# A change to a kernel

A Trainium2 kernel in raw Bass. Each change is traced through the code before it is run; then its result is given, and at the end why.

## The inputs

From the reference program:

~~~python
kernel_name = 'mk_seq_postln_d1_jaxref_r8_f053d9'
~~~

The reference program's inputs, by name, type and shape:

~~~text
L0_attn_q: float32 [4, 512, 128]
L0_attn_Wq: float32 [128, 128]
L0_attn_Wk: float32 [128, 128]
L0_attn_Wv: float32 [128, 128]
L0_attn_Wo: float32 [128, 128]
L0_attn_bo: float32 [128]
L0_ffn_Wqkv: float32 [6, 128, 3072]
L0_ffn_q_scale: float32 [6, 64]
L0_ffn_k_scale: float32 [6, 64]
L0_ffn_Wo: float32 [6, 1024, 128]
L0_ffn_ln_g: float32 [6, 128]
L0_ffn_ln_b: float32 [6, 128]
L0_ffn_W1: float32 [6, 128, 682]
L0_ffn_b1: float32 [6, 682]
L0_ffn_W2: float32 [6, 341, 128]
L0_ffn_b2: float32 [6, 128]
~~~

## The kernel

This version passes the check below. Parts that the changes do not touch are left out, as marked.

~~~python
from contextlib import ExitStack
import math
import numpy as np
import concourse.bass as bass
from concourse import mybir
F32 = mybir.dt.float32
BF16 = mybir.dt.bfloat16
F16 = mybir.dt.float16
U16 = mybir.dt.uint16
ALU = mybir.AluOpType
ACT = mybir.ActivationFunctionType
AX = mybir.AxisListType
P = 128
B, L, C = 4, 512, 128
TPB = L // P
TPL = B * TPB
LN_EPS = 1e-5
XW = L + 8
# ... lines 19 to 21 left out
DEPTH = 6
TILES = DEPTH * TPL
HEADS, DH = 16, 64
INNER = HEADS * DH
PAIRS = HEADS // 2
WIN = 32
WPT = P // WIN
FF = int(C * 4 * 2 / 3)
FCH = -(-FF // P)
BIAS = 2 * FF + FCH * P
FFN_COLS = BIAS + 2 * FCH + 3
STAGED = 3
FOLD_STEPS = 3
GH = 4
GROUPS = HEADS // GH
AG = B * 4
UNITS = DEPTH * B
# ... lines 39 to 45 stand in the diff
    with ExitStack() as ctx:
        def sb(name, shape, dt=F32):
            return ctx.enter_context(nc.sbuf_tensor(name, shape, dt))
        def sem(name):
            return ctx.enter_context(nc.semaphore(name))
        w_sb = sb("a_w", [P, 3 * C])
        wo_sb = sb("a_wo", [P, C])
        bo_sb = sb("a_bo", [P, C])
# ... lines 54 to 74 left out
        total = sb("a_total", [P, TPB, P])
        stats = sb("a_stats", [P, TPB, 6])
        mv = sb("a_mv", [P, TPB, 2])
        rstd = sb("a_rstd", [P, TPB])
# ... lines 79 to 83 left out
        rows_in, loaded = sem("a_rows_in"), sem("a_loaded")
        boot, k_zero, step_ok = sem("a_boot"), sem("a_k_zero"), sem("a_step_ok")
        xT_mm, xT_ok, qkv_mm, qkv_ok, v_ok, splitq_ok, splitk_ok, cut_ok, chain = map(
            sem, ["a_xT_mm", "a_xT_ok", "a_qkv_mm", "a_qkv_ok", "a_v_ok", "a_splitq_ok", "a_splitk_ok", "a_cut_ok",
                  "a_chain"])
        turnq_mm, turnk_mm, qT_ok, kT_ok, p1_mm, max_ok, m_ok, m_mm, mT_ok, mrow_ok = map(
            sem, ["a_turnq_mm", "a_turnk_mm", "a_qT_ok", "a_kT_ok", "a_p1_mm", "a_max_ok", "a_m_ok", "a_m_mm",
                  "a_mT_ok", "a_mrow_ok"])
        sT_mm, exp_ok, o_mm, oT_ok, back_mm, rden_ok, o_ok, oc_mm, oc_ok, y_mm = map(
            sem, ["a_sT_mm", "a_exp_ok", "a_o_mm", "a_oT_ok", "a_back_mm", "a_rden_ok", "a_o_ok", "a_oc_mm", "a_oc_ok",
                  "a_y_mm"])
        sum_ok, res_ok, bn_ok, mv_ok, eps_ok, rstd_ok, x1_ok, x1T_mm, xw_ok = map(
            sem, ["a_sum_ok", "a_res_ok", "a_bn_ok", "a_mv_ok", "a_eps_ok", "a_rstd_ok", "a_x1_ok", "a_x1T_mm",
# ... lines 97 to 100 left out
        def rows(b):
            return x1_tok[:, b * TPB:(b + 1) * TPB, :]
        block = ctx.enter_context(nc.Block())
        @block.sync
        def _(sp):
            sp.dma_start(ident[:], eye).then_inc(rows_in, 16)
            sp.dma_start(x1_tok[:], x.rearrange("b (t p) c -> p (b t) c", p=P)).then_inc(rows_in, 16)
            sp.dma_start(w_sb[:], wqkvT).then_inc(rows_in, 16)
            sp.dma_start(wo_sb[:], woT).then_inc(loaded, 16)
            sp.dma_start(bo_sb[:], bo.broadcast_to([P, C])).then_inc(loaded, 16)
            sp.dma_start(qT[64:AROWS].bitcast(U16), q_const).then_inc(loaded, 16)
            sp.dma_start(kT[64:AROWS].bitcast(U16), k_const).then_inc(loaded, 16)
            sp.dma_start(relu_sb[:].bitcast(U16), relu_const).then_inc(loaded, 16)
            sp.dma_start(slope_sb[:].bitcast(U16), slope_const).then_inc(loaded, 16)
            for to, weights, arrived in first_weights:
                sp.dma_start(to, weights, allow_slow_non_contiguous=True).then_inc(arrived, 16)
            for G in range(AG):
                g = G % 4
                upto(sp, mT_ok, G + 1)
                for piece in range(3):
                    sp.dma_start(qT[48 + piece:49 + piece, 4 * g:4 * g + 4, :], mT[4 * piece:4 * piece + 4, :]
                                 ).then_inc(mrow_ok, 16)
            sp.wait_ge(mrow_ok, AG * 3 * 16)
        @block.tensor
        def _(pe):
# ... lines 126 to 157 left out
            def turn_maxima(G):
# ... lines 159 to 163 left out
                for t in range(TPB):
                    last = pe.matmul(misc[0:12, 0:2, :].bitcast(BF16).rearrange("p a n -> p (a n)")[
                        :, t * P:(t + 1) * P],
                        m_tok[:, t].rearrange("p a h -> p (a h)"), identb[:], start=True, stop=True,
                        is_transpose=True)
# ... lines 169 to 181 left out
            def weigh(G, j):
# ... lines 183 to 186 left out
                for n in range(4):
                    last = pe.matmul(o_bank[32 * n:32 * n + 32, :], v_ext[:, j, 4 * (G % 4) + n, :],
                                     prob[:, j % 2, n, :], start=(j == 0), stop=(j == TPB - 1),
                                     skip_group_check=True)
                last.then_inc(o_mm, 1)
            def turn_back(G):
# ... lines 193 to 200 left out
                for t in range(TPB):
                    last = pe.matmul(misc[:, t, :], oT[:, t * P:(t + 1) * P], ident[:], start=True, stop=True,
                                     is_transpose=True)
                last.then_inc(back_mm, 1)
            def project(b):
                if b:
                    pe.wait_ge(xT_ok, b)
                for t in range(TPB):
                    last = pe.matmul(misc[:, t, :], x1_tok[:, b * TPB + t, :], ident[:], start=True, stop=True,
                                     is_transpose=True)
# ... lines 211 to 298 left out
        def _(act):
            def copy(out, in_):
                return act.activation(out, in_, ACT.Copy)
# ... lines 302 to 348 left out
        def _(pool):
# ... lines 350 to 407 left out
        def _(dve):
# ... lines 409 to 442 left out
            def turned(G, part):
# ... lines 444 to 477 left out
            def shifted(b):
# ... lines 479 to 481 left out
                dve.tensor_copy(x_shift[64:P, b * XW + 1:b * XW + 1 + L], flat[64:P]).then_inc(xw_ok, 1)
# ... lines 483 to 522 left out
            dve.tensor_copy(identb[:], ident[:]).then_inc(boot, 1)
# ... lines 524 to 538 left out
            tail(B - 1)
def value_parts(slot, wqkv, wo, layer):
    raw = slot.rearrange("p h c -> p (h c)")
    to = raw[:, 0:INNER].rearrange("p (q a d) -> p a q d", a=2, d=DH)
    parts = []
    for a in range(2):
        at = 2 * INNER + a * (INNER // 2)
        parts += [(to[:, a], wqkv[layer][:, at:at + INNER // 2].rearrange("p (q d) -> p q d", d=DH))]
    return parts + [(raw[:, INNER:2 * INNER], wo[layer])]
def projection_block(wqk, wqkv, layer, part, half, lo=0, hi=HEADS):
    to = wqk[:, layer % 2, part, half, lo * DH // 2:hi * DH // 2].rearrange("p (h d) -> p h d", d=DH // 2)
    columns = wqkv[layer][:, part * INNER:(part + 1) * INNER].rearrange("p (h g d) -> p g h d", g=2, d=DH // 2)
# ... lines 551 to 557 stand in the diff
            return ctx.enter_context(nc.sbuf_tensor(name, shape, dt))
        def ps(name, shape):
            return ctx.enter_context(nc.psum_tensor(name, shape, F32))
        def sem(name):
            return ctx.enter_context(nc.semaphore(name))
        same_head = sb("same_head", [P, P])
        pick_head = sb("pick_head", [P, GH])
        sq = sb("sq", [P, 2, L])
# ... lines 566 to 568 left out
        rq = sb("rq", [P, 2, TPB * GH])
        rq_sum = sb("rq_sum", [P, TPB * GH])
        log8 = sb("log8", [P, 1])
        pk = sb("pk", [P, 4, L])
        pq = sb("pq", [P, 4, L])
# ... lines 574 to 580 left out
        prob = sb("prob", [P, 2, TPB * GH, 2 * WIN])
        den = sb("den", [P, TPB * GH])
        rden = sb("rden", [P, TPB * GH])
        pT = sb("pT", [P, 2, 2, TPB * GH, WIN])
        zT = sb("zT", [P, 2, WPT, TPB, GH, WIN])
        xk_own = sb("xk_own", [P, 2, TPB, P])
        xk_prev = sb("xk_prev", [P, 2, TPB, P])
        stats = sb("stats", [P, TPB, 6])
# ... lines 589 to 594 stand in the diff
        bank_z = ps("bank_z", [P, WPT, L])
        bank_y = ps("bank_y", [P, L])
        bank_f = ps("bank_f", [P, L])
        const_ok, prev_zero, kpad_zero = map(sem, ["const_ok", "prev_zero", "kpad_zero"])
        k_mm, q_mm, sumk_mm, sumq_mm, s_mm, z_mm, y_mm = map(
            sem, ["k_mm", "q_mm", "sumk_mm", "sumq_mm", "s_mm", "z_mm", "y_mm"])
        xk_mm, xt_mm, xnT_mm, gate_mm, lin_mm, ff_mm = map(
            sem, ["xk_mm", "xt_mm", "xnT_mm", "gate_mm", "lin_mm", "ff_mm"])
        sqk_ok, sqq_ok, lnk_ok, rk_ok, lnq_ok, rq_ok, exp_ok, z01_ok, z23_ok, xk_ok, xnT_ok, gelu_ok = map(
            sem, ["sqk_ok", "sqq_ok", "lnk_ok", "rk_ok", "lnq_ok", "rq_ok", "exp_ok", "z01_ok", "z23_ok", "xk_ok",
                  "xnT_ok", "gelu_ok"])
        sqk0_ok, sqq0_ok, pk2_ok, pq2_ok = map(sem, ["sqk0_ok", "sqq0_ok", "pk2_ok", "pq2_ok"])
        pk_ok, pq_ok, floor_ok, den_ok, rden_ok, pT_ok, mask_ok, max_ok, floorq_ok, lower_ok = map(
            sem, ["pk_ok", "pq_ok", "floor_ok", "den_ok", "rden_ok", "pT_ok", "mask_ok", "max_ok", "floorq_ok", "lower_ok"])
        xa_ok, xf_ok, bn_ok, mv_ok, xn_ok, hid_ok = map(sem, ["xa_ok", "xf_ok", "bn_ok", "mv_ok", "xn_ok", "hid_ok"])
        sumk_ok, sumq_ok, rotk_ok, kfin_ok, qfin_ok, pn_ok, eps_ok, rstd_ok = map(
# ... lines 611 to 616 stand in the diff
                eng.wait_ge(s, (n + 1) * each)
        def quarter(n):
            return 0 <= n < QUARTERS
        def unit_at(s, stage):
            u, left = divmod(s - LAG_FF - stage, GROUPS)
            return u if left == 0 and 0 <= u < UNITS else None
        def rows_at(s):
            u, left = divmod(s - 1, GROUPS)
# ... lines 625 to 630 stand in the diff
            return ff(u, BIAS + k, BIAS + k + 1)
        def cols(u, lo=0, hi=P, shift=0):
            at = (u % B) * XW + shift
            return x_shift[lo:hi, at:at + L]
        def tile_cols(u, t):
            at = (u % B) * XW + t * P
            return x_shift[:, at:at + P]
        wvT = zT[:].rearrange("p a w t h q -> p (a w t h q)")[:, 0:2 * INNER].rearrange("p (l q c) -> p l q c", l=2, c=P)
        def raw_values(layer, p):
            return wvo[layer].rearrange("p h c -> p (h c)")[:, p * P:(p + 1) * P]
        def raw_outputs(layer, p):
            return raw_values(layer, PAIRS + p)
        def half_heads(i, a):
            at = 8 * (i % 2) + a
            return wvo[i // 2][:, at:at + 7:2, :]
        block = ctx.enter_context(nc.Block())
        @block.sync
        def _(sp):
            def load_projection(layer, piece):
                part, half, lo = piece // 4, piece // 2 % 2, piece % 2 * HEADS // 2
                sp.dma_start(*projection_block(wqk_sb, wqkv, layer, part, half, lo, lo + HEADS // 2)
                             ).then_inc(qk_loaded, 16)
            def step(s):
                n = s
                layer, left = divmod(s - 4 - OUTPUT, 16)
                if left == 0 and 0 <= layer < DEPTH - 1:
                    after(sp, xf_ok, B * layer - 1)
                    sp.dma_start(ffn_sb[:, (layer + 1) % 2], ffn[layer + 1]).then_inc(ffn_loaded, 16)
                if quarter(n):
                    after(sp, s_mm, n - 1)
                    for half, ok in ((0, kfin0_ok), (1, kfin_ok)):
                        after(sp, ok, n)
                        for p in range(2):
                            sp.dma_start(kpad[half:P:2, p, WIN:WIN + L],
                                         kfin[64 * p:64 * p + 64, half, :]).then_inc(kpad_in, 16)
                    for half, ok in ((0, qfin0_ok), (1, qfin_ok)):
                        after(sp, ok, n)
                        for p in range(2):
                            sp.dma_start(qpair[half:P:2, p, :],
                                         qfin[64 * p:64 * p + 64, half, :]).then_inc(qpair_in, 16)
                u = rows_at(s)
                if u is not None:
                    after(sp, xk_ok, u)
                    after(sp, z_mm, 4 * (u - 2) + 3)
                    sp.dma_start(xk_prev[WIN:P, u % 2], xk_own[0:P - WIN, u % 2]).then_inc(prev_in, 16)
                    sp.dma_start(xk_prev[0:WIN, u % 2, 1:TPB], xk_own[P - WIN:P, u % 2, 0:TPB - 1]).then_inc(prev_in, 16)
                layer, left = divmod(s, 16)
                if 2 <= left < 10 and layer + 1 < DEPTH:
                    after(sp, q_mm, 16 * layer - 1)
                    load_projection(layer + 1, left - 2)
            for layer in range(STAGED, DEPTH):
                for part in value_parts(wvo[layer], wqkv, wo, layer):
                    sp.dma_start(*part).then_inc(vo_loaded[layer], 16)
            sp.wait_ge(prev_zero, 1)
# ... lines 685 to 690 stand in the diff
                u, g = divmod(n, GROUPS)
                for half in range(2):
                    last = pe.matmul(bank_a[:, half, :],
                                     wqk_sb[:, layer_of(u) % 2, part, half, g * P:(g + 1) * P], cols(u),
                                     start=True, stop=True)
                last.then_inc(mm, 1)
            def weigh_rows(n):
                u = n // GROUPS
                for t in range(TPB):
                    for c, rows in enumerate((xk_prev, xk_own)):
                        for w in range(WPT):
                            at = slice(WIN * w, WIN * w + WIN)
# ... lines 703 to 705 left out
                last.then_inc(z_mm, 1)
            def project_out(n, lo, hi):
                u, g = divmod(n, GROUPS)
                for hh in range(lo, hi):
                    last = pe.matmul(bank_y[:].rearrange("p (t w q) -> p t w q", w=WPT, q=WIN),
# ... lines 711 to 713 left out
                                     skip_group_check=True)
                return last
            def scores(n):
                for t in range(TPB):
                    for p in range(2):
                        for w in range(WPT):
                            for e in range(2):
                                at, rows = t * P + w * WIN, slice(64 * e, 64 * e + 64)
# ... lines 722 to 734 left out
            def fold(i):
# ... lines 736 to 739 left out
                for k in range(PAIRS // 2):
                    for a in range(2):
                        rows = slice(64 * a, 64 * a + 64)
# ... lines 743 to 749 left out
            def turn(out, tiles, mm):
                for t in range(TPB):
                    last = pe.matmul(out[:, t * P:(t + 1) * P], tiles(t), ident[:], start=True, stop=True,
                                     is_transpose=True)
                last.then_inc(mm, 1)
            def step(s):
# ... lines 756 to 794 left out
                if quarter(n):
                    after(pe, sumk_ok, n)
                    after(pe, floorq_ok, c)
                    pe.matmul(bank_f[:], same_head[:], sumk[:], start=True, stop=True).then_inc(sumk_mm, 1)
# ... lines 799 to 823 left out
                if quarter(h):
                    project_out(h, 3, 4).then_inc(y_mm, 1)
# ... lines 826 to 837 left out
                if u_gate is not None:
# ... lines 839 to 844 left out
                    first_half(bank_f, u_gate, 1, 2).then_inc(gate_mm, 1)
                if u_lin is not None:
                    after(pe, gelu_ok, u_lin)
                    first_half(bank_z[:, 2, :], u_lin, 0, 0)
                    first_half(bank_z[:, 3, :], u_lin, 0, 1)
                    after(pe, floor_ok, min(n, QUARTERS - 1))
                    after(pe, floorq_ok, min(c, QUARTERS - 1))
                    first_half(bank_f, u_lin, 0, 2).then_inc(lin_mm, 1)
                if u_out is not None:
                    after(pe, hid_ok, u_out)
                    for j in range(FCH):
                        m = min(P, FF - j * P)
# ... lines 857 to 862 stand in the diff
        def _(act):
            def copy(out, in_):
                return act.activation(out, in_, ACT.Copy)
            def values_turned(i):
                after(act, vturn_mm, i)
                after(act, fold_mm, 2 * (i // 2 - 1) - 1)
                at = slice(4 * (i % 2), 4 * (i % 2) + 4)
                copy(wvT[:, i // 2 % 2, at].rearrange("p q c -> p (q c)"), bank_y[:]).then_inc(wvT_ok, 1)
            def even_heads(i):
                after(act, fold_mm, i)
                copy(half_heads(i, 0), bank_z[:, 2, :].rearrange("p (k c) -> p k c", c=P)).then_inc(even_ok, 1)
            def exponentials(n, lo, hi):
                for i in range(lo, hi):
                    last = act.activation(prob[:, n % 2, i, :], s_in[:, n % 2, i, :], ACT.Exp,
                                          bias=lower[:, n % 2, i:i + 1], scale=rq[:, n % 2, i:i + 1])
                return last
            def step(s):
                n, c, d, e = s, s - 1, s - 2, s - 3
                u_back, u_gelu = unit_at(s, NORM), unit_at(s, LINEAR)
# ... lines 882 to 888 stand in the diff
                    for j, bank in ((2, bank_f), (0, bank_z[:, 2, :]), (1, bank_z[:, 3, :])):
                        m = min(P, FF - j * P)
                        last = act.activation(hid[0:m, j, :], bank[0:m, :], ACT.Gelu, bias=ff_column(u_gelu, FCH + j)[0:m])
                    last.then_inc(gelu_ok, 1)
                    if quarter(n):
                        after(act, k_mm, n)
                        after(act, sumq_ok, n - 1)
                        act.activation(sq[:, 0, :], bank_a[:, 0, :], ACT.Square).then_inc(sqk0_ok, 1)
                    act.preload_act_table_set("natural_log_exp_and_others")
                    if quarter(n):
                        after(act, pk2_ok, n)
                        act.activation(sq[:, 1, :], bank_a[:, 1, :], ACT.Square).then_inc(sqk_ok, 1)
# ... lines 901 to 905 left out
                    if quarter(n):
                        after(act, floor_ok, n)
                        act.activation(rk[:], rk[:], ACT.Ln).then_inc(lnk_ok, 1)
                        after(act, lnk_ok, n)
                        act.activation(rk[:], rk[:], ACT.Exp, scale=-0.5).then_inc(rk_ok, 1)
                    if quarter(d):
                        exponentials(d, 10, 11)
                    if quarter(c):
                        after(act, floorq_ok, c)
                        after(act, lower_ok, c - 2)
                        act.activation(rq[:, c % 2], rq_sum[:], ACT.Ln).then_inc(lnq_ok, 1)
                        after(act, lnq_ok, c)
                        act.activation(rq[:, c % 2], rq[:, c % 2], ACT.Exp, bias=log8[:], scale=-0.5).then_inc(rq_ok, 1)
                    if quarter(n):
                        after(act, q_mm, n)
                        after(act, sumk_ok, n)
                        act.activation(sq[:, 0, :], bank_a[:, 0, :], ACT.Square).then_inc(sqq0_ok, 1)
                    if quarter(e):
# ... lines 924 to 926 left out
                        copy(z[:, 2:4, :], bank_z[:, 2:4, :]).then_inc(z23_ok, 1)
# ... lines 928 to 930 left out
                        copy(z[:, 0:2, :], bank_z[:, 0:2, :]).then_inc(z01_ok, 1)
                    if quarter(n):
                        after(act, pq2_ok, n)
                        act.activation(sq[:, 1, :], bank_a[:, 1, :], ACT.Square).then_inc(sqq_ok, 1)
                    if quarter(d):
                        exponentials(d, 11, 15)
                else:
# ... lines 938 to 942 left out
                    if quarter(n):
                        after(act, k_mm, n)
                        after(act, sumq_ok, n - 1)
                        act.activation(sq[:, 0, :], bank_a[:, 0, :], ACT.Square).then_inc(sqk0_ok, 1)
# ... lines 947 to 950 left out
                    if quarter(n):
                        after(act, pk2_ok, n)
                        act.activation(sq[:, 1, :], bank_a[:, 1, :], ACT.Square).then_inc(sqk_ok, 1)
# ... lines 954 to 958 left out
                    if u_own is not None:
                        after(act, xk_mm, u_own)
                        after(act, z_mm, 4 * (u_own - 2) + 3)
                        copy(xk_own[:, u_own % 2].rearrange("p t c -> p (t c)"), bank_z[:, 2, :]).then_inc(xk_ok, 1)
                    if quarter(d):
                        exponentials(d, 6, 12)
                    u_turned = unit_at(c, NORM)
# ... lines 966 to 970 left out
                    if quarter(n):
                        after(act, floor_ok, n)
                        act.activation(rk[:], rk[:], ACT.Ln).then_inc(lnk_ok, 1)
                        after(act, lnk_ok, n)
                        act.activation(rk[:], rk[:], ACT.Exp, scale=-0.5).then_inc(rk_ok, 1)
# ... lines 976 to 979 left out
                        act.activation(sq[:, 0, :], bank_a[:, 0, :], ACT.Square).then_inc(sqq0_ok, 1)
                    if quarter(c):
                        after(act, floorq_ok, c)
                        after(act, lower_ok, c - 2)
                        act.activation(rq[:, c % 2], rq_sum[:], ACT.Ln).then_inc(lnq_ok, 1)
                        after(act, lnq_ok, c)
                        act.activation(rq[:, c % 2], rq[:, c % 2], ACT.Exp, bias=log8[:], scale=-0.5).then_inc(rq_ok, 1)
                    if quarter(e):
# ... lines 988 to 990 left out
                        copy(z[:, 2:4, :], bank_z[:, 2:4, :]).then_inc(z23_ok, 1)
                    if quarter(n):
                        after(act, pq2_ok, n)
                        act.activation(sq[:, 1, :], bank_a[:, 1, :], ACT.Square).then_inc(sqq_ok, 1)
                    if quarter(d):
                        exponentials(d, 12, 16).then_inc(exp_ok, 1)
                    if quarter(e):
# ... lines 998 to 1000 left out
                        copy(z[:, 0:2, :], bank_z[:, 0:2, :]).then_inc(z01_ok, 1)
# ... lines 1002 to 1011 left out
        def _(pool):
            def step(s):
                n, c, e = s, s - 1, s - 3
                u_back = unit_at(s, NORM)
                if quarter(e):
                    after(pool, rden_ok, e)
                    pool.tensor_tensor(prob[:, e % 2], prob[:, e % 2],
                                       rden[:].unsqueeze(2).broadcast_to([P, TPB * GH, 2 * WIN]),
                                       ALU.mult).then_inc(pn_ok, 1)
                if u_back is not None:
                    after(pool, mv_ok, u_back)
                    after(pool, xn_ok, u_back - 1)
                    pool.tensor_tensor(rstd[:], mv[:, :, 1], eps[:, 0:TPB], ALU.add).then_inc(eps_ok, 1)
                    after(pool, eps_ok, u_back)
                    pool.tensor_tensor(rstd[:], rstd[:], halfneg[:, 0:TPB], ALU.pow).then_inc(rstd_ok, 1)
                if quarter(n):
                    after(pool, sqk_ok, n)
                    after(pool, sumk_mm, n - 1)
                    pool.tensor_tensor(sumk[:], sq[:, 0, :], sq[:, 1, :], ALU.add).then_inc(sumk_ok, 1)
# ... lines 1031 to 1033 left out
                    pool.tensor_tensor(kfin[:, 1, :], pk[:, 2, :], pk[:, 3, :], ALU.add).then_inc(rotk_ok, 1)
                    after(pool, rk_ok, n)
                    after(pool, rotk_ok, n)
                    pool.tensor_tensor(kfin[:, 0, :], rk[:], kfin[:, 0, :], ALU.mult).then_inc(kfin0_ok, 1)
                    pool.tensor_tensor(kfin[:, 1, :], rk[:], kfin[:, 1, :], ALU.mult).then_inc(kfin_ok, 1)
                    after(pool, pq_ok, n)
                    after(pool, qpair_in, n - 1, 64)
                    pool.tensor_tensor(qfin[:, 0, :], pq[:, 0, :], pq[:, 1, :], ALU.subtract).then_inc(qfin0_ok, 1)
                    pool.tensor_tensor(qfin[:, 1, :], pq[:, 2, :], pq[:, 3, :], ALU.add).then_inc(qfin_ok, 1)
                if quarter(c):
                    after(pool, max_ok, c)
                    after(pool, rq_ok, c)
                    after(pool, exp_ok, c - 2)
                    pool.tensor_tensor(lower[:, c % 2], s_max[:], rq[:, c % 2], ALU.mult).then_inc(lower_ok, 1)
                if quarter(n):
# ... lines 1049 to 1054 stand in the diff
            pool.memset(xk_prev[:].rearrange("p a t c -> p (a t c)"), 0.0).then_inc(prev_zero, 1)
            pool.wait_ge(prev_zero, 1)
            for hh in range(GH):
                pool.memset(same_head[32 * hh:32 * hh + 32, 32 * hh:32 * hh + 32], 1.0)
                last = pool.memset(pick_head[32 * hh:32 * hh + 32, 2 * (hh % 2) + hh // 2:2 * (hh % 2) + hh // 2 + 1], 1.0)
            last.then_inc(const_ok, 1)
            pool.wait_ge(const_ok, 1)
            for s in range(STEPS_ALL):
                step(s)
        @block.vector
        def _(dve):
            def odd_heads(i):
                after(dve, fold_mm, i)
                dve.tensor_copy(half_heads(i, 1), bank_z[:, 3, :].rearrange("p (k c) -> p k c", c=P)).then_inc(odd_ok, 1)
            def factors(n, part):
                layer = layer_of(n // GROUPS)
                first, second = (scale_sb[:, 2 * part + half, layer:layer + 1] for half in range(2))
                return first, second, rot_sb[:, 2 * part, :], rot_sb[:, 2 * part + 1, :]
            def second_products(n, part, out):
                first, second, cos, sin = factors(n, part)
                dve.scalar_tensor_tensor(out[:, 1, :], bank_a[:, 1, :], second, sin, ALU.mult, ALU.mult)
                return dve.scalar_tensor_tensor(out[:, 2, :], bank_a[:, 1, :], second, cos, ALU.mult, ALU.mult)
            def first_products(n, part, out):
                first, second, cos, sin = factors(n, part)
                dve.scalar_tensor_tensor(out[:, 0, :], bank_a[:, 0, :], first, cos, ALU.mult, ALU.mult)
                return dve.scalar_tensor_tensor(out[:, 3, :], bank_a[:, 0, :], first, sin, ALU.mult, ALU.mult)
# ... lines 1081 to 1086 stand in the diff
                    after(dve, den_ok, e)
                    after(dve, pn_ok, e - 1)
                    dve.reciprocal(rden[:], den[:]).then_inc(rden_ok, 1)
                if quarter(n):
                    after(dve, k_mm, n)
                    after(dve, rotk_ok, n - 1)
                    second_products(n, 1, pk).then_inc(pk2_ok, 1)
                    after(dve, sqk0_ok, n)
                    first_products(n, 1, pk).then_inc(pk_ok, 1)
                if s < FOLD_STEPS:
                    odd_heads(4 * s)
                if quarter(c):
                    after(dve, sumq_mm, c)
                    after(dve, lnq_ok, c - 1)
                    dve.tensor_scalar(rq_sum[:], bank_f[:, 0:TPB * GH], 1e-24, None, ALU.max).then_inc(floorq_ok, 1)
                if quarter(e):
                    after(dve, pn_ok, e)
                    after(dve, z_mm, e - 2)
                    dve.transpose(pT[:, e % 2].rearrange("p k h q -> p h k q"),
                                  prob[:, e % 2].rearrange("p h (k n) -> p h k n", n=WIN)).then_inc(pT_ok, 1)
                if quarter(c):
# ... lines 1108 to 1111 left out
                    dve.tensor_tensor(s_in[:, c % 2, 8:16, :], bank_z[:, 1, :].rearrange("p (h n) -> p h n", n=2 * WIN),
                                      mask_sb[:], ALU.add).then_inc(mask_ok, 1)
                if quarter(n):
                    after(dve, sumk_mm, n)
                    after(dve, kfin_ok, n - 1)
                    dve.tensor_scalar(rk[:], bank_f[:], 1e-24, None, ALU.max).then_inc(floor_ok, 1)
# ... lines 1118 to 1124 left out
                if quarter(n):
                    after(dve, q_mm, n)
                    after(dve, qfin_ok, n - 1)
                    second_products(n, 0, pq).then_inc(pq2_ok, 1)
                    after(dve, sqq0_ok, n)
                    first_products(n, 0, pq).then_inc(pq_ok, 1)
# ... lines 1131 to 1134 left out
                if u_add is not None:
# ... lines 1136 to 1138 left out
                    dve.tensor_tensor(hi, bank_y[64:P, :], hi, ALU.add).then_inc(xa_ok, 1)
# ... lines 1140 to 1142 left out
                if u_sum is not None:
# ... lines 1144 to 1147 left out
                    last.then_inc(bn_ok, 1)
                    after(dve, bn_ok, u_sum)
                    for t in range(TPB):
                        last = dve.bn_aggr(mv[:, t, :], stats[:, t, :])
                    last.then_inc(mv_ok, 1)
                if u_out is not None:
                    after(dve, ff_mm, u_out)
                    lo, hi = cols(u_out, 0, 64), cols(u_out, 64, P, 1)
                    dve.scalar_tensor_tensor(lo, bank_z[0:64, 3, :], ff_column(u_out, 2 * FCH)[0:64], lo, ALU.add, ALU.add)
                    dve.scalar_tensor_tensor(hi, bank_z[64:P, 3, :], ff_column(u_out, 2 * FCH)[64:P], hi, ALU.add,
                                             ALU.add).then_inc(xf_ok, 1)
                if u_lin is not None:
                    after(dve, lin_mm, u_lin)
                    for j, bank in enumerate((bank_z[:, 2, :], bank_z[:, 3, :], bank_f)):
                        m = min(P, FF - j * P)
# ... lines 1163 to 1242 stand in the diff
    half = np.arange(0, DH, 2, dtype=np.float32)
    inv_freq = (np.float32(1.0) / np.power(np.float32(10000.0), half / np.float32(DH))).astype(np.float32)
    t = np.arange(L, dtype=np.float32)
    freqs = t[:, None] * inv_freq[None, :]
    base = (half + np.float32(0.4 * DH)) / np.float32(1.4 * DH)
    power = (t - L // 2) / np.float32(WIN // 2)
    scale = np.power(base[None, :], power[:, None]).astype(np.float32)
    cos, sin = np.cos(freqs), np.sin(freqs)
    inv = np.float32(1.0) / scale
    rows = np.stack([cos * scale, sin * scale, cos * inv, sin * inv]).astype(np.float32)
    return np.ascontiguousarray(np.tile(rows.transpose(2, 0, 1), (GH, 1, 1)))
# ... lines 1254 to 1260 left out
def three_parts(a):
    out, a = [], np.asarray(a, dtype=np.float64)
    for _ in range(3):
        part = (a.astype(np.float32).view(np.uint32) & np.uint32(0xFFFF0000)).view(np.float32)
# ... lines 1265 to 1279 left out
        for part in three_parts(slope * inside):
# ... lines 1281 to 1284 left out
        for part in three_parts(np.broadcast_to(slope, (AH, L))):
# ... lines 1286 to 1296 left out
def attention_then_local_layers(nc, A, out):
    with ExitStack() as ctx:
        def sb(name, shape, dt=F32):
            return ctx.enter_context(nc.sbuf_tensor(name, shape, dt))
        ident = sb("ident", [P, P])
        identb = sb("identb", [P, P], BF16)
        halfneg = sb("halfneg", [P, HEADS])
        eps = sb("eps", [P, TPB])
        wqk_sb = sb("wqk_sb", [P, 2, 2, 2, INNER // 2])
        ffn_sb = sb("ffn_sb", [P, 2, FFN_COLS])
        wvo_low = sb("wvo_low", [P, STAGED, HEADS, P])
        qk_loaded, ffn_loaded = (ctx.enter_context(nc.semaphore(n)) for n in ("qk_loaded", "ffn_loaded"))
        vo_loaded = [ctx.enter_context(nc.semaphore(f"vo{k}_loaded")) for k in range(DEPTH)]
# ... lines 1310 to 1312 left out
        for part in range(2):
# ... lines 1314 to 1316 left out
        scale_sb = sb("scale_sb", [P, 4, DEPTH])
        rot_sb = sb("rot_sb", [P, 4, L])
        mask_sb = sb("mask_sb", [P, 8, 2 * WIN])
        const_in = ctx.enter_context(nc.semaphore("const_in"))
        for hh in range(GH):
            for row in range(4):
                columns = A["scales"].rearrange("a (l n) -> (a n) l", l=DEPTH)
                at = 2 * (row // 2) * DH + (row % 2) * (DH // 2)
                first_weights += [(scale_sb[32 * hh:32 * hh + 32, row, :], columns[at:at + DH // 2], const_in)]
        first_weights += [(rot_sb[:], A["rot"], const_in), (mask_sb[:], A["masks"], const_in)]
        x_shift = sb("x_shift", [P, B * XW])
        x1_tok = sb("x1_tok", [P, TPL, P])
        alibi_attention(nc, (A["x"], A["eye"], A["a_wqkv"], A["a_wo"], A["a_bo"], A["q_const"], A["k_const"],
                             A["relu_const"], A["slope_const"]), (x_shift, x1_tok, ident, identb, halfneg, eps),
                        first_weights)
# ... lines 1332 to 1340 stand in the diff
    a = {"x": i["L0_attn_q"]}
    a["a_wqkv"] = np.concatenate([i[n].T for n in ("L0_attn_Wq", "L0_attn_Wk", "L0_attn_Wv")], 1)
    a["a_wo"] = i["L0_attn_Wo"].T
    a["a_bo"] = i["L0_attn_bo"].reshape(1, C)
    wqkv = i["L0_ffn_Wqkv"]
    v = wqkv[:, :, 2 * INNER:].reshape(DEPTH, C, PAIRS, 2, DH).transpose(0, 1, 3, 2, 4).reshape(DEPTH, C, INNER)
    a["wqkv"] = np.concatenate([wqkv[:, :, :2 * INNER], v], -1)
    a["wo"] = i["L0_ffn_Wo"].reshape(DEPTH, PAIRS, P, C).transpose(0, 2, 1, 3).reshape(DEPTH, P, PAIRS * C)
    pad = FCH * P - FF
    w2 = np.concatenate([i["L0_ffn_W2"], np.zeros((DEPTH, pad, C), np.float32)], 1)
    w2 = w2.reshape(DEPTH, FCH, P, C).transpose(0, 2, 1, 3).reshape(DEPTH, P, FCH * C)
    b1 = np.concatenate([i["L0_ffn_b1"].reshape(DEPTH, 2, FF), np.zeros((DEPTH, 2, pad), np.float32)], -1)
    b1 = b1.reshape(DEPTH, 2 * FCH, P).transpose(0, 2, 1)
    columns = [i[n][:, :, None] for n in ("L0_ffn_b2", "L0_ffn_ln_g", "L0_ffn_ln_b")]
# ... lines 1355 to 1373 left out
~~~

## The check

Each version is built for the chip and then run in the instruction-level simulator with its race detector on. The run must end, and the outputs must be finite and agree with the reference within bounds. A version can fail by a data race, a semaphore race, a deadlock, NaN or inf, wrong values, a read of memory that it has not written, or a refusal by the build. The simulator fills memory that was never written with NaN and refuses most reads of bytes that still belong to an earlier tile.

## Change 1, to the kernel above

~~~diff
--- before.py
+++ after.py
@@ -39,7 +39,8 @@
 QUARTERS = UNITS * GROUPS
 LAG_FF = 7
 ADD, SUM, NORM, GATE, LINEAR, OUTPUT = 0, 1, 2, 3, 4, 5
-STEPS_ALL = QUARTERS+4+OUTPUT
+LAST = {QUARTERS: UNITS - 4, QUARTERS + 1: UNITS - 3, QUARTERS + 5: UNITS - 2, QUARTERS + 9: UNITS - 1}
+STEPS_ALL = QUARTERS + 11
 def alibi_attention(nc, args, state, first_weights):
     x, eye, wqkvT, woT, bo, q_const, k_const, relu_const, slope_const = args
     x_shift, x1_tok, ident, identb, halfneg, eps = state
@@ -551,7 +552,8 @@
     return to, columns[:, half, lo:hi]
 def local_layers(nc, args, state, held):
     wqkv, ffn, wo = args
-    x_shift, ident, halfneg, eps = state
+    x_shift, x1_tok, ident, halfneg, eps, out = state
+    out_v = out.rearrange("b (t p) c -> b p t c", p=P)
     (wqk_sb, wvo, ffn_sb, scale_sb, rot_sb, mask_sb), (qk_loaded, ffn_loaded, const_in, vo_loaded) = held
     with ExitStack() as ctx:
         def sb(name, shape, dt=F32):
@@ -589,6 +591,9 @@
         mv = sb("mv", [P, TPB, 2])
         rstd = sb("rstd", [P, TPB])
         xn = sb("xn", [P, TPB, P])
+        f_stats = sb("f_stats", [P, TPB, 6])
+        f_mv = sb("f_mv", [P, TPB, 2])
+        f_rstd = sb("f_rstd", [P, TPB])
         xnT = sb("xnT", [P, L])
         hid = sb("hid", [P, FCH, L])
         bank_a = ps("bank_a", [P, 2, L])
@@ -611,6 +616,8 @@
             sem, ["sumk_ok", "sumq_ok", "rotk_ok", "kfin_ok", "qfin_ok", "pn_ok", "eps_ok", "rstd_ok"])
         vturn_mm, wvT_ok, fold_mm, even_ok, odd_ok = map(sem, ["vturn_mm", "wvT_ok", "fold_mm", "even_ok", "odd_ok"])
         kpad_in, qpair_in, prev_in = sem("kpad_in"), sem("qpair_in"), sem("prev_in")
+        turn_f, total_f, stats_f, mv_f, eps_f, rstd_f, y_f, stored = map(
+            sem, ["turn_f", "total_f", "stats_f", "mv_f", "eps_f", "rstd_f", "y_f", "stored"])
         qfin0_ok, kfin0_ok = sem("qfin0_ok"), sem("kfin0_ok")
         def after(eng, s, n, each=1):
             if n >= 0:
@@ -625,6 +632,8 @@
             return u if left == 0 and 0 <= u < UNITS else None
         def layer_of(u):
             return u // B
+        def tokens(bank, b):
+            return bank[:, b, :].rearrange("p (t n) -> p t n", n=P)
         def ff(u, lo, hi):
             return ffn_sb[:, layer_of(u) % 2, lo:hi]
         def ff_column(u, k):
@@ -685,6 +694,11 @@
             sp.wait_ge(kpad_zero, 1)
             for s in range(STEPS_ALL):
                 step(s)
+                if s - 1 in LAST:
+                    b = LAST[s - 1] % B
+                    sp.wait_ge(y_f, b + 1)
+                    sp.dma_start(out_v[b], tokens(pq, b)).then_inc(stored, 16)
+            sp.wait_ge(stored, 16 * B)
         @block.tensor
         def _(pe):
             def project(n, part, mm):
@@ -857,6 +871,21 @@
                         last = pe.matmul(bank_z[:, 3, :], ff(u_out, 2 * FF + j * P, 2 * FF + (j + 1) * P)[0:m], hid[0:m, j, :],
                                          start=(j == 0), stop=(j == FCH - 1))
                     last.then_inc(ff_mm, 1)
+                if s in LAST:
+                    u, b = LAST[s], LAST[s] % B
+                    pe.wait_ge(sqq_ok, QUARTERS)
+                    pe.wait_ge(pq_ok, QUARTERS)
+                    pe.wait_ge(xf_ok, u + 1)
+                    if b > 1:
+                        pe.wait_ge(total_f, b - 1)
+                    at = b * XW
+                    for t in range(TPB):
+                        for half in range(2):
+                            rows = slice(64 * half, 64 * half + 64)
+                            last = pe.matmul(bank_a[:, b % 2, t * P + 64 * half:t * P + 64 * half + 64],
+                                             x_shift[rows, at + t * P + half:at + t * P + half + P], ident[rows, rows],
+                                             start=True, stop=True, is_transpose=True, skip_group_check=True)
+                    last.then_inc(turn_f, 1)
             for s in range(STEPS_ALL):
                 step(s)
         @block.scalar
@@ -882,7 +911,40 @@
                 u_rows = rows_at(s)
                 if quarter(e) and unit_at(s - 1, LINEAR) is not None:
                     exponentials(e, 15, TPB * GH).then_inc(exp_ok, 1)
-                if u_gelu is not None:
+                if s >= QUARTERS:
+                    if u_gelu is not None:
+                        act.preload_act_table(ACT.Gelu)
+                        after(act, gate_mm, u_gelu)
+                        after(act, ff_mm, u_gelu - 1)
+                        for j, bank in ((2, bank_f), (0, bank_z[:, 2, :]), (1, bank_z[:, 3, :])):
+                            m = min(P, FF - j * P)
+                            last = act.activation(hid[0:m, j, :], bank[0:m, :], ACT.Gelu, bias=ff_column(u_gelu, FCH + j)[0:m])
+                        last.then_inc(gelu_ok, 1)
+                        act.preload_act_table_set("natural_log_exp_and_others")
+                    if quarter(d):
+                        after(act, lower_ok, d)
+                        after(act, pT_ok, d - 2)
+                        after(act, den_ok, d - 2)
+                        exponentials(d, 0, 16).then_inc(exp_ok, 1)
+                    u_turned = unit_at(c, NORM)
+                    if u_turned is not None:
+                        after(act, ffn_loaded, layer_of(u_turned), 16)
+                        after(act, xnT_mm, u_turned)
+                        after(act, lin_mm, u_turned - 1)
+                        act.activation(xnT[:], bank_z[:, 3, :], ACT.Identity, bias=ff_column(u_turned, 2 * FCH + 2), scale=ff_column(u_turned, 2 * FCH + 1)).then_inc(xnT_ok, 1)
+                    if quarter(c):
+                        after(act, floorq_ok, c)
+                        after(act, lower_ok, c - 2)
+                        act.activation(rq[:, c % 2], rq_sum[:], ACT.Ln).then_inc(lnq_ok, 1)
+                        after(act, lnq_ok, c)
+                        act.activation(rq[:, c % 2], rq[:, c % 2], ACT.Exp, bias=log8[:], scale=-0.5).then_inc(rq_ok, 1)
+                    if quarter(e):
+                        after(act, z_mm, e)
+                        after(act, y_mm, e - 2)
+                        z = zT[:, e % 2].rearrange("p w t h q -> p w (t h q)")
+                        copy(z[:, 2:4, :], bank_z[:, 2:4, :]).then_inc(z23_ok, 1)
+                        copy(z[:, 0:2, :], bank_z[:, 0:2, :]).then_inc(z01_ok, 1)
+                elif u_gelu is not None:
                     act.preload_act_table(ACT.Gelu)
                     after(act, gate_mm, u_gelu)
                     after(act, ff_mm, u_gelu - 1)
@@ -1049,6 +1111,14 @@
                     after(pool, sqq_ok, n)
                     after(pool, sumq_mm, n - 1)
                     pool.tensor_tensor(sumq[:], sq[:, 0, :], sq[:, 1, :], ALU.add).then_inc(sumq_ok, 1)
+                if s in LAST:
+                    b = LAST[s] % B
+                    pool.wait_ge(mv_f, b + 1)
+                    if b:
+                        pool.wait_ge(y_f, b)
+                    pool.tensor_tensor(f_rstd[:], f_mv[:, :, 1], eps[:, 0:TPB], ALU.add).then_inc(eps_f, 1)
+                    pool.wait_ge(eps_f, b + 1)
+                    pool.tensor_tensor(f_rstd[:], f_rstd[:], halfneg[:, 0:TPB], ALU.pow).then_inc(rstd_f, 1)
             pool.memset(log8[:], math.log(8.0))
             pool.memset(same_head[:], 0.0)
             pool.memset(pick_head[:], 0.0)
@@ -1081,6 +1151,13 @@
             def step(s):
                 n, c, d, e = s, s - 1, s - 2, s - 3
                 u_add, u_sum, u_back, u_lin, u_out = (unit_at(s, k) for k in (ADD, SUM, NORM, LINEAR, OUTPUT))
+                if s - 1 in LAST:
+                    b = LAST[s - 1] % B
+                    dve.wait_ge(rstd_f, b + 1)
+                    for t in range(TPB):
+                        last = dve.tensor_scalar(pq[:, b, t * P:(t + 1) * P], pk[:, b, t * P:(t + 1) * P], f_mv[:, t, 0:1],
+                                                 f_rstd[:, t:t + 1], ALU.subtract, ALU.mult)
+                    last.then_inc(y_f, 1)
                 if quarter(e):
                     after(dve, exp_ok, e)
                     dve.tensor_reduce(den[:], prob[:, e % 2], AX.X, ALU.add).then_inc(den_ok, 1)
@@ -1163,80 +1240,27 @@
                         last = dve.scalar_tensor_tensor(hid[0:m, j, :], bank[0:m, :], ff_column(u_lin, j)[0:m],
                                                         hid[0:m, j, :], ALU.add, ALU.mult)
                     last.then_inc(hid_ok, 1)
+                if s in LAST:
+                    b = LAST[s] % B
+                    dve.wait_ge(turn_f, b + 1)
+                    dve.wait_ge(rotk_ok, QUARTERS)
+                    dve.wait_ge(qfin_ok, QUARTERS)
+                    dve.tensor_tensor(tokens(pk, b), tokens(bank_a, b % 2), x1_tok[:, b * TPB:(b + 1) * TPB, :],
+                                      ALU.add).then_inc(total_f, 1)
+                    dve.wait_ge(total_f, b + 1)
+                    for t in range(TPB):
+                        last = dve.bn_stats(f_stats[:, t, :], pk[:, b, t * P:(t + 1) * P])
+                    last.then_inc(stats_f, 1)
+                    dve.wait_ge(stats_f, b + 1)
+                    if b:
+                        dve.wait_ge(y_f, b)
+                    for t in range(TPB):
+                        last = dve.bn_aggr(f_mv[:, t, :], f_stats[:, t, :])
+                    last.then_inc(mv_f, 1)
             dve.memset(kpad[:].rearrange("p a n -> p (a n)"), 0.0).then_inc(kpad_zero, 1)
             dve.wait_ge(const_in, 16 * 18)
             for s in range(STEPS_ALL):
                 step(s)
-def last_norm(nc, out, x_shift, x1_tok, ident, halfneg, eps):
-    out_v = out.rearrange("b (t p) c -> b p t c", p=P)
-    with ExitStack() as ctx:
-        def sb(name, shape, dt=F32):
-            return ctx.enter_context(nc.sbuf_tensor(name, shape, dt))
-        def sem(name):
-            return ctx.enter_context(nc.semaphore(name))
-        feat = sb("feat", [P, TPB, P])
-        total = sb("total", [P, TPB, P])
-        stats = sb("f_stats", [P, TPB, 6])
-        mv = sb("f_mv", [P, TPB, 2])
-        rstd = sb("f_rstd", [P, TPB])
-        y = sb("f_y", [P, B, TPB, P])
-        turned = ctx.enter_context(nc.psum_tensor("f_turned", [P, TPB, P], F32))
-        feat_ok, turn_mm, sum_ok, bn_ok, mv_ok, eps_ok, rstd_ok, y_ok, stored = map(
-            sem, ["feat_ok", "turn_mm", "sum_ok", "f_bn_ok", "f_mv_ok", "f_eps_ok", "f_rstd_ok", "f_y_ok", "stored"])
-        block = ctx.enter_context(nc.Block())
-        @block.scalar
-        def _(act):
-            for b in range(B):
-                if b:
-                    act.wait_ge(turn_mm, b)
-                act.activation(feat[0:64].rearrange("p t n -> p (t n)"), x_shift[0:64, b * XW:b * XW + L], ACT.Copy)
-                act.activation(feat[64:P].rearrange("p t n -> p (t n)"), x_shift[64:P, b * XW + 1:b * XW + 1 + L],
-                               ACT.Copy).then_inc(feat_ok, 1)
-        @block.tensor
-        def _(pe):
-            for b in range(B):
-                pe.wait_ge(feat_ok, b + 1)
-                if b:
-                    pe.wait_ge(sum_ok, b)
-                for t in range(TPB):
-                    last = pe.matmul(turned[:, t, :], feat[:, t, :], ident[:], start=True, stop=True,
-                                     is_transpose=True)
-                last.then_inc(turn_mm, 1)
-        @block.vector
-        def _(dve):
-            for b in range(B):
-                dve.wait_ge(turn_mm, b + 1)
-                if b:
-                    dve.wait_ge(y_ok, b)
-                dve.tensor_tensor(total[:], turned[:], x1_tok[:, b * TPB:(b + 1) * TPB, :], ALU.add).then_inc(sum_ok, 1)
-                dve.wait_ge(sum_ok, b + 1)
-                for t in range(TPB):
-                    last = dve.bn_stats(stats[:, t, :], total[:, t, :])
-                last.then_inc(bn_ok, 1)
-                dve.wait_ge(bn_ok, b + 1)
-                for t in range(TPB):
-                    last = dve.bn_aggr(mv[:, t, :], stats[:, t, :])
-                last.then_inc(mv_ok, 1)
-                dve.wait_ge(rstd_ok, b + 1)
-                for t in range(TPB):
-                    last = dve.tensor_scalar(y[:, b, t, :], total[:, t, :], mv[:, t, 0:1], rstd[:, t:t + 1],
-                                             ALU.subtract, ALU.mult)
-                last.then_inc(y_ok, 1)
-        @block.gpsimd
-        def _(pool):
-            for b in range(B):
-                pool.wait_ge(mv_ok, b + 1)
-                if b:
-                    pool.wait_ge(y_ok, b)
-                pool.tensor_tensor(rstd[:], mv[:, :, 1], eps[:], ALU.add).then_inc(eps_ok, 1)
-                pool.wait_ge(eps_ok, b + 1)
-                pool.tensor_tensor(rstd[:], rstd[:], halfneg[:, 0:TPB], ALU.pow).then_inc(rstd_ok, 1)
-        @block.sync
-        def _(sp):
-            for b in range(B):
-                sp.wait_ge(y_ok, b + 1)
-                sp.dma_start(out_v[b], y[:, b]).then_inc(stored, 16)
-            sp.wait_ge(stored, 16 * B)
 def bf16_bits(a):
     return (np.ascontiguousarray(a, dtype=np.float32).view(np.uint32) >> 16).astype(np.uint16)
 def rotary_base():
@@ -1332,9 +1356,8 @@
         wvo_high = sb("wvo_high", [P, DEPTH - STAGED, HEADS, P])
         wvo = [wvo_low[:, k] for k in range(STAGED)] + [wvo_high[:, k] for k in range(DEPTH - STAGED)]
         local_layers(nc, (A["wqkv"], A["ffn"], A["wo"]),
-                     (x_shift, ident, halfneg, eps), ((wqk_sb, wvo, ffn_sb, scale_sb, rot_sb, mask_sb),
+                     (x_shift, x1_tok, ident, halfneg, eps, out), ((wqk_sb, wvo, ffn_sb, scale_sb, rot_sb, mask_sb),
                                                       (qk_loaded, ffn_loaded, const_in, vo_loaded)))
-        last_norm(nc, out, x_shift, x1_tok, ident, halfneg, eps)
 def laid_out(i):
     def swapped(a):
         return np.concatenate([a[:, DH // 2:], a[:, :DH // 2]], -1)
~~~

### Trace

1. Hunks in order.
- Constants: `LAST` and `STEPS_ALL = QUARTERS + 11`, so the step loops run 107 trips, not 105.
- `local_layers` arguments: `x1_tok` and `out` arrive; `out_v` is the stored view.
- New SBUF `f_stats`, `f_mv`, `f_rstd`; eight new semaphores; `tokens(bank, b)`.
- SP: store of `pq[:, b]` one step after each `LAST` step, then a final wait on `stored`.
- PE: transposes of `x_shift` into `bank_a[:, b % 2]`.
- ACT: a new branch for `s >= QUARTERS`.
- Pool: `f_rstd` from `f_mv`.
- DVE: normalisation at the head of step `s` when `s - 1 in LAST`; sum and statistics at the end of a `LAST` step.
- `last_norm` and its call are removed.

2. Constants. UNITS = 24, QUARTERS = 96, so `LAST = {96: 20, 97: 21, 101: 22, 105: 23}`, with b = 0, 1, 2, 3. `unit_at(s, OUTPUT)` solves s - 12 = 4u: u = 20 at 92, 21 at 96, 22 at 100, 23 at 104. Each tail thus comes at or after its unit's OUTPUT step in program order. Normalisation falls at 97, 98, 102, 106, and 106 is the last trip of 107. In steps 105 and 106 `unit_at` gives u = 24 at most, which its bound rejects.

3. Layout on PE. The residual keeps rows 0 to 63 at `at` and rows 64 to 127 at `at + 1`, as `cols(u_out, 64, P, 1)` shows. The transposes take `at + t * P + half`, so half 1 carries the shift. Input is [64, 128], identity [64, 64] on the same partitions, output [128, 64] at column `t * P + 64 * half`. For b = 3, t = 3, half = 1 the columns run to 512, one bank exactly. Channels land in order, which matches the removed `feat` copies.

4. Is `bank_a` free? Its printed readers are the Square activations and the DVE products. PE waits `sqq_ok >= 96` and `pq_ok >= 96`; the q halves are the last reads of quarter 95 on both engines, and the k reads stand earlier on those queues. For reuse, b = 2 waits `total_f >= 1`, the sum of b = 0 in the same bank; b = 3 waits 2. While DVE reads bank 0, PE may write bank 1, a different bank. `bank_a` uses in the left-out PE lines cannot be seen.

5. Could the two halves collide? They use row tiles 0-63 and 64-127 and write the same bank and quadrants back to back. The Trainium skill (PSUM) says two TensorE writes from different row tiles of one tiling mode into one bank × quadrant raise a collision on silicon, and that software must synchronise them. No wait separates the halves here. Whether the simulator's check models two writes of one engine this way is not stated; both are one queue, and matmuls start and complete in program order. This stays open as a risk. The accumulate bits do no harm: `start=True` clears bits, not data, and nothing accumulates.

6. DVE tail, b = 0 at step 96. It waits `turn_f >= 1`, `rotk_ok >= 96`, `qfin_ok >= 96`, then writes `pk[:, 0]`. `rotk_ok` is incremented by the pool's read of `pk` planes 2 and 3; the left-out lines before it must hold the planes 0 and 1 read. The ordinary overwrite of `pk` also depends on `rotk_ok` (`after(dve, rotk_ok, n - 1)`). `pq` is fully read at `qfin_ok`, after `qfin0_ok` on the same queue. Shapes are [P, 4, 128] for all three operands, one of them in PSUM.

7. Semaphore chain. `total_f` 1 before `bn_stats`, `stats_f` 1 before `bn_aggr`, `mv_f` 1 before the pool's add, `eps_f` 1 before its power, `rstd_f` 1 before `tensor_scalar` at step 97. For b = 1, `bn_aggr` waits `y_f >= 1`, and the pool waits `y_f >= 1`, so `f_mv` and `f_rstd` are not overwritten while read. `f_stats` is rewritten at 97 only after DVE met `rstd_f >= 1`, which follows `mv_f` 1. b = 3 repeats this with 3 and 4. Each semaphore has one incrementing instruction per b. `f_stats`, `f_mv` and `f_rstd` are all written before their first read.

8. Does the chain stall? At 96 DVE finishes `u_out` = 21 before its tail; PE issues `ff_mm` for 21 before its own tail. The pool's tail at 96 waits on DVE's tail, whose needs are PE's tail and pool work of step 95. DVE at 97 waits the pool's step 96. No engine waits on a later step of another. SP at 97 waits `y_f >= 1`, issued by DVE at the head of 97, and SP has no later loads that others need: `rows_at` ends at s = 93, weights earlier.

9. ACT counts at the border. s = 95 is a gelu step (u = 21) in the old branch, leaving entry 15 of quarter 93. At s = 96 the retained top line runs `exponentials(e, 15, ...)` for e = 93, incrementing `exp_ok` to 94. The new branch runs d = 94 at 96 and d = 95 at 97 whole, giving 95 and 96. At 98, e = 95 but `unit_at(97, LINEAR)` is None, so no second increment. The removed k and q parts are empty since n >= 96.

10. ACT order. At 96: exponentials of 94 wait `lower_ok` for 94 (pool, step 95) and `pT_ok`, `den_ok` for 92. Then `floorq_ok` for 95 (DVE, step 96), which sits behind `rden` work for e = 93 there; `exp_ok` for 93 came first. `pow`-free `Ln` and `Exp` follow with `lnq_ok` between. The z copies of e = 93 come last, again after the scaling as in the old branches. At 97 `lower_ok` for 95 needs `rq_ok` for 95, given at 96.

11. ACT, units. `unit_at(c, NORM)` is non-None at 98 and 102, `u_gelu` at 99 and 103. `xnT` waits `xnT_mm` and `lin_mm`, and precedes the z copies of 95 at 98, the same relative order as the old else branch. Gelu at 99 loads its table first and restores the other set after. `xk_own` copies end with u = 23, whose rows step is 93. PE's exact order around bank_z in steps 96 to 98 is left out.

12. Is a store safe? `pq[:, b]` is written under `y_f` and no later b touches that plane; SP waits `y_f >= b + 1`, then `stored >= 64`. `pk` and `pq` hold four planes of 512, so b = 3 fits. `x1_tok` is written in the earlier block only. New SBUF is 144 bytes a partition.

13. Weighing. Layout, counts and waits agree on every printed line. The riskiest new access is the overwrite of `bank_a`, closed by `pe.wait_ge(pq_ok, QUARTERS)` with the `sqq_ok` wait. What remains is the pair of row tiles in one bank, a possible conflict report, and the unseen PE order against the reordered ACT tail, a possible deadlock. The forecast is a pass, with a conflict as the next likeliest result.

Verdict before the run: it passes the check (chance of passing: 75 in 100).

### Result

The version failed with a data race.

~~~text
PsumBankConflict: PSUM bank conflict (core 0): PE WRITE(bank_a) and the earlier PE WRITE(bank_a) both use PSUM bank 0, partitions 0-31, and nothing orders them: the earlier instruction is PE instruction #13007 and engine PE is only synchronized with PE instructions through #12998. PSUM collision: two Tensor Engine matmuls from different row tiles (stationary operands at SBUF partitions 0 and 64, tiling mode 64x128) write the same PSUM bank quadrant (partitions 0-127 and 0-127) without ordering. The PE array runs different row tiles of one tiling mode concurrently; on trn2 this is NRT error 1004 (PSUM_COLLISION) at 4 or more fp32 columns per matmul and silently wrong sums at 1-2 columns.
Prior Instruction I-19582 :  PE Matmult wait:S[xf_ok]>=21 out=[dt.float32@bank_a_set:[[1024, 128], [1, 64]]] in=[dt.float32@ident_set:[[128, 64], [1, 64]], dt.float32@x_shift_set:[[2080, 64], [1, 128]]] start_tensor_calc=True stop_tensor_calc=True is_transpose=True tile_size=(64, 128) tile_position=(0, 0) 
Current Instruction I-19583 :  PE Matmult out=[dt.float32@bank_a_set+64:[[1024, 128], [1, 64]]] in=[dt.float32@ident_set+8256:[[128, 64], [1, 64]], dt.float32@x_shift_set+133121:[[2080, 64], [1, 128]]] start_tensor_calc=True stop_tensor_calc=True is_transpose=True tile_size=(64, 128) tile_position=(64, 0) 
~~~

## Trying a fix

Step 5 found this: I-19582 and I-19583 are halves 0 and 1 at t = 0, b = 0, on row tiles (0, 0) and (64, 0), both into `bank_a` plane 0. Separate planes keep every pair of halves apart; both planes must then be read before b + 1.

~~~diff
--- before.py
+++ after.py
@@ -877,11 +877,11 @@
                     pe.wait_ge(pq_ok, QUARTERS)
                     pe.wait_ge(xf_ok, u + 1)
-                    if b > 1:
-                        pe.wait_ge(total_f, b - 1)
+                    if b:
+                        pe.wait_ge(total_f, b)
                     at = b * XW
                     for t in range(TPB):
                         for half in range(2):
                             rows = slice(64 * half, 64 * half + 64)
-                            last = pe.matmul(bank_a[:, b % 2, t * P + 64 * half:t * P + 64 * half + 64],
+                            last = pe.matmul(bank_a[:, half, t * P + 64 * half:t * P + 64 * half + 64],
                                              x_shift[rows, at + t * P + half:at + t * P + half + P], ident[rows, rows],
                                              start=True, stop=True, is_transpose=True, skip_group_check=True)
@@ -1246,6 +1246,9 @@
                     dve.wait_ge(rotk_ok, QUARTERS)
                     dve.wait_ge(qfin_ok, QUARTERS)
-                    dve.tensor_tensor(tokens(pk, b), tokens(bank_a, b % 2), x1_tok[:, b * TPB:(b + 1) * TPB, :],
-                                      ALU.add).then_inc(total_f, 1)
+                    for half in range(2):
+                        lo, hi = 64 * half, 64 * half + 64
+                        last = dve.tensor_tensor(tokens(pk, b)[:, :, lo:hi], tokens(bank_a, half)[:, :, lo:hi],
+                                                 x1_tok[:, b * TPB:(b + 1) * TPB, lo:hi], ALU.add)
+                    last.then_inc(total_f, 1)
                     dve.wait_ge(total_f, b + 1)
                     for t in range(TPB):
~~~

Row tile 0 now writes only plane 0 and row tile 64 only plane 1, each one bank. PE waits for `total_f` to reach b, so both planes are read before reuse; of PE's tails, DVE's sum for b needs none after the one for b, so no cycle arises. The two sums fill all 128 channels and increment `total_f` once per b. The remaining risk is a fault that this one hid in the reordered ACT tail, against left-out PE lines. Chance of passing: 84 in 100.

The patched version passed the check.

The pass confirms that giving each half its own bank removes the conflict, and that the version ends with right values; it was not run on a chip. The patch cures the fault. It gives up the change's alternation of banks by `b % 2`. For b = 2 and 3 the new `total_f` wait adds no order: `xf_ok` at 23 and 24 already follows DVE's sum for b - 1.

## Why change 1 failed

The deciding rule is in the Trainium skill (PSUM) and in the message: different row tiles may not access one bank at the same time, and software must order them. Disjoint columns do not help. Before the change, `last_norm` copied both halves into `feat` and transposed all 128 rows at once, so no second row tile took part.

The fault is not confined to the simulator: these matmuls write 64 fp32 columns each, in the range for which the message names NRT error 1004. No chip run of this kernel is shown.

The trace in hindsight. Step 5 found the right pair and rule and left it open as a risk, but set against it: "both are one queue, and matmuls start and complete in program order". Program order was taken as protection, although the rule just cited names two TensorE writes and asks software to synchronise them. The TensorE page also describes matmuls on different row groups running concurrently while still starting and ending in order.

The slice `rows` and the shared index `b % 2` already showed two row tiles in one bank.

Step 4 checked `bank_a` only against other engines and other values of `b`. Step 13's "Layout, counts and waits agree on every printed line" contradicts step 5's open risk. Step 13 also names the overwrite of `bank_a` as the riskiest new access and calls it closed by the `pq_ok` and `sqq_ok` waits. Those waits order PE only against DVE and ACT; the riskier access was the unordered pair of transposes, so the forecast of a pass was wrong. The deadlock that step 13 kept open did not appear: the patched version has the same ACT lines and ended in the simulator.

To carry over. When a full-height matmul or transpose is split into pieces at different row positions, check that unordered pieces from different row tiles of one tiling mode do not write one PSUM bank and quadrant. Disjoint columns and queue order do not separate them.
